# A change to a kernel

A Trainium2 kernel in raw Bass. Each change is traced through the code before it is run; then its result is given, and at the end why.

## The inputs

The reference program's inputs, by name, type and shape:

~~~text
L0_attn_x: float32 [16, 256, 128]
L0_attn_gamma_in: float32 [128]
L0_attn_Wq: float32 [128, 1024]
L0_attn_Wk: float32 [128, 1024]
L0_attn_Wv: float32 [128, 1024]
L0_attn_gnn_w: float32 [2, 64, 64]
L0_attn_gnn_b: float32 [2, 64]
L0_attn_lin_w: float32 [64, 64]
L0_attn_lin_b: float32 [64]
L0_attn_Wo: float32 [1024, 128]
L0_attn_gamma_out: float32 [128]
L0_ffn_norm_weight: float32 [128]
L0_ffn_router_weight: float32 [8, 128]
L0_ffn_gate_up_weight: float32 [8, 704, 128]
L0_ffn_down_weight: float32 [8, 128, 352]
L0_ffn_residual_alpha: float32 []
~~~

## The kernel

This version passes the check below. Parts that the changes do not touch are left out, as marked.

~~~python
from contextlib import ExitStack
import concourse.bass as bass
from concourse import mybir
P = 128
BATCHES, TOKENS, DIM = 16, 256, 128
HEADS, DHEAD = 16, 64
PAIRS = HEADS // 2
TILES = TOKENS // P
HD = HEADS * DHEAD
ALL = BATCHES * TOKENS
EXPERTS, HID = 8, 352
SORTED = BATCHES - 2
KEPT = BATCHES - SORTED
BT = KEPT * TILES
BLOCK = BT * P
CHOICES = 2
SIDE = TILES * CHOICES
ROOM = SORTED * TILES
STEPS = SORTED * SIDE + EXPERTS
UNROLL = 4
GROUPS = STEPS // UNROLL
SLOT_ROWS = (EXPERTS * ROOM + EXPERTS) * P
CLEAR = 8
CHUNKS = [(c, min(P, HID - c)) for c in range(0, HID, P)]
NC = len(CHUNKS)
EPS_LN, EPS_RMS = 1e-5, 1e-6
MASKED = -3.0e38
SCALE = DHEAD ** -0.5
f32, f32r, bf16, u32 = mybir.dt.float32, mybir.dt.float32r, mybir.dt.bfloat16, mybir.dt.uint32
ALU = mybir.AluOpType
ACT = mybir.ActivationFunctionType
X = mybir.AxisListType.X
assert STEPS % UNROLL == 0 and SLOT_ROWS % (CLEAR * P) == 0
class Signal:
    def __init__(self, sem, per):
        self.sem, self.per = sem, per
    def wait(self, engine, turn, k):
        engine.wait_ge(self.sem, turn * self.per + k)
def build_program(nc, x, wq, wk, wv, wvT, gnn_w, gnn_b, lin_wT, lin_b, wo, gamma_in, gamma_out,
                  norm_w, routerT, guT, downT, alpha, slots, out):
    ctx = ExitStack()
    attn = ExitStack()
    def sb(name, shape, dt=f32, where=ctx):
        return where.enter_context(nc.sbuf_tensor(name, shape, dt))
    def sem(name):
        return ctx.enter_context(nc.semaphore(name))
    with ctx:
        bank = [ctx.enter_context(nc.psum_tensor(f"bank{i}", [P, 512], f32)) for i in range(8)]
        x_all = sb("x_all", [P, BATCHES * TILES, DIM])
        y_all = sb("y_all", [P, BATCHES * TILES, DIM])
        ident = sb("ident", [P, P])
        half = sb("half", [P, TILES])
        gout = sb("gout", [P, DIM])
        normw = sb("normw", [P, 1])
        hold = sb("hold", [P, 1])
        rtT = sb("rtT", [P, EXPERTS])
        alph = sb("alph", [P, 1])
        lb = sb("lb", [P, 1])
        gin = sb("gin", [P, 1])
        yb = sb("yb", [P, 1])
        yT = sb("yT", [P, TOKENS])
        zT = sb("zT", [P, TOKENS])
        st4 = sb("st4", [P, TILES, 6])
        mv4 = sb("mv4", [P, TILES, 2])
        ve4 = sb("ve4", [P, TILES])
        rs4 = sb("rs4", [P, TILES])
# ... lines 67 to 105 left out
        sz_hi = sb("sz_hi", [P, 2, P], f32r)
        sz_lo = sb("sz_lo", [P, 2, P], f32r)
        shid = sb("shid", [P, 2, NC * P])
        def at(name, shape, dt=f32):
            return sb(name, shape, dt, attn)
        raw = at("raw", [P, 3, HD])
        wvt = at("wvt", [P, PAIRS, P])
        linT = at("linT", [P, P])
        maskf = at("maskf", [P, P])
        before_f = at("before_f", [P, P])
        w_hi = at("w_hi", [P, 2, HD], f32r)
        w_lo = at("w_lo", [P, 2, HD], f32r)
        v_hi = at("v_hi", [P, HD], f32r)
        v_lo = at("v_lo", [P, HD], f32r)
        vnat = at("vnat", [P, TILES, HD])
        ea = at("ea", [P, 3, 2, P])
        eb = at("eb", [P, 3, 2, 2 * P])
        deg = at("deg", [P, 3, 4, DHEAD])
        qT = at("qT", [P, 2, TOKENS])
        kT = at("kT", [P, 2, 2, TOKENS])
        gt0 = at("gt0", [P, PAIRS, 2, TOKENS])
        gt1 = at("gt1", [P, PAIRS, 2, P])
        gvT = at("gvT", [P, PAIRS, TOKENS])
        vT = at("vT", [P, PAIRS, TOKENS])
        aT = at("aT", [P, PAIRS, TOKENS])
        f1T = at("f1T", [P, 4, TOKENS])
        g1 = at("g1", [P, 2, TILES, P])
        dT = at("dT", [P, TOKENS])
        z1 = at("z1", [P, 2, TOKENS])
        z2 = at("z2", [P, 2, TOKENS])
        f2T = at("f2T", [P, 2, TOKENS])
        wo_sb = at("wo_sb", [P, PAIRS, P])
        gw = at("gw", [P, 2, P])
        gb = at("gb", [P, 2])
        cy_hi = at("cy_hi", [P, P], f32r)
        cy_lo = at("cy_lo", [P, P], f32r)
        lwo = at("lwo", [P, PAIRS, P])
        ident_bf = at("ident_bf", [P, P], bf16)
        mask = at("mask", [P, 2, P], bf16)
        idw = at("idw", [P, 2 * P])
        stat = at("stat", [P, TILES, 6])
# ... lines 147 to 152 left out
        xt_lo = at("xt_lo", [P, TOKENS], f32r)
        nmax = at("nmax", [P, 3, 4])
        ssum = at("ssum", [P, 3, 4])
        den = at("den", [P, 3, 4])
# ... lines 157 to 173 left out
        w_dn = sem("w_dn")
        k_pool, k_dve, k_pe, k_act = sem("k_pool"), sem("k_dve"), sem("k_pe"), sem("k_act")
        d_ln = Signal(sem("d_ln"), 8)
        p_ln = Signal(sem("p_ln"), 2)
# ... lines 178 to 181 left out
        a_v = Signal(sem("a_v"), 4)
        s_qk, a_qk = Signal(sem("s_qk"), PAIRS), Signal(sem("a_qk"), PAIRS)
        s_s = Signal(sem("s_s"), 2 * PAIRS)
        d_max = Signal(sem("d_max"), 2 * PAIRS)
        a_exp = Signal(sem("a_exp"), 2 * PAIRS)
        d_e = Signal(sem("d_e"), PAIRS)
        d_w = Signal(sem("d_w"), PAIRS)
# ... lines 189 to 209 left out
        z_free = Signal(sem("z_free"), 16 * SIDE)
        w_clear, d_tab, k_row, k_eq = sem("w_clear"), sem("d_tab"), sem("k_row"), sem("k_eq")
        w_zin = [Signal(sem(f"w_zin{i}"), 16) for i in range(UNROLL)]
        w_zout = [Signal(sem(f"w_zout{i}"), 16) for i in range(UNROLL)]
        s_tz, a_zh, d_zlo = Signal(sem("s_tz"), 1), Signal(sem("a_zh"), 1), Signal(sem("d_zlo"), 1)
        s_gu, a_silu, d_hid = Signal(sem("s_gu"), 1), Signal(sem("a_silu"), 1), Signal(sem("d_hid"), 1)
        s_ht, a_ht = Signal(sem("s_ht"), 1), Signal(sem("a_ht"), 1)
        s_down, d_zout = Signal(sem("s_down"), 1), Signal(sem("d_zout"), 1)
        d_zt, d_comb = sem("d_zt"), sem("d_comb")
        k_gu = sem("k_gu")
        s_gt, s_up, a_sg, d_h = sem("s_gt"), sem("s_up"), sem("a_sg"), sem("d_h")
        s_dn, d_acc = sem("s_dn"), sem("d_acc")
        w_got = [sem(f"w_got{i}") for i in range(UNROLL)]
        d_fin, w_out = sem("d_fin"), sem("w_out")
        def xt(t):
            return slice(t * P, (t + 1) * P)
        def tokens(b):
            return bass.ds(b * TILES, TILES)
        SMALL_ALL = 17 * 16
        POWERS = (3, 9, 13)
        NORMED = 14
        GAP, ONE_HOT = 3, 7
        TABLES = 11
        LOGITS, PLACES = slice(0, TILES * EXPERTS), slice(0, (SIDE + 1) * EXPERTS)
        KEPT_Z = STEPS - 4
        LATE = 2
        def step(g, i):
            return g * UNROLL + i
        def live(g, i):
            return not isinstance(g, int) or 0 <= step(g, i) < STEPS
        def turn(g, i):
            return g + i // UNROLL, i % UNROLL
        def at_step(g, i):
            return bass.ds(step(g, i), 1)
        block = ctx.enter_context(nc.Block())
        @block.sync
        def _(sp):
# ... lines 247 to 252 left out
            for n, w in enumerate((wq, wk, wv)):
                sp.dma_start(raw[:, n, :], w).then_inc(w_w, 16)
            sp.dma_start(wvt[:, :, :], wvT.rearrange("(g p) d -> p g d", p=P)).then_inc(w_w, 16)
            sp.dma_start(wo_sb[:, :, :], wo.rearrange("(g p) d -> p g d", p=P)).then_inc(w_w, 16)
            sp.wait_ge(k_pool, 1)
            for h in range(2):
                at_ = slice(h * DHEAD, (h + 1) * DHEAD)
                for l in range(2):
                    sp.dma_start(gw[at_, l, at_], gnn_w[l]).then_inc(w_small, 16)
# ... lines 262 to 264 left out
            sp.dma_start(x_all[:, TILES:, :], xv[:, TILES:, :]).then_inc(w_x, 16)
            sp.wait_ge(k_pool, 3)
            for r in range(0, SLOT_ROWS, CLEAR * P):
                sp.dma_start(slots[r:r + CLEAR * P, :].rearrange("(p r) d -> p (r d)", p=P),
                             zero[:, :]).then_inc(w_clear, 16)
            sp.wait_ge(k_dve, 5)
            for c, (at_, n) in enumerate(CHUNKS):
                sp.dma_start(dn[0:n, :, c, :], downT[:, at_:at_ + n, :].rearrange("e p d -> p e d")).then_inc(w_dn, 16)
# ... lines 273 to 276 left out
            def rows_of(regs, g):
                if isinstance(g, int) and not 0 <= g < GROUPS:
                    return None
                sp.load(regs, step_row[0:1, bass.ds(g * UNROLL, UNROLL)])
                return [sp.snap(r, min_val=0, max_val=SLOT_ROWS - P) for r in regs]
            def load(g, i, row):
                if live(g, i - UNROLL):
                    s_tz.wait(sp, step(g, i - UNROLL), 1)
                sp.dma_start(zin[:, i, :], slots[bass.ds(row, P), :]).then_inc(w_zin[i].sem, 16)
            def store(g, i, row):
                d_zout.wait(sp, step(g, i), 1)
                sp.dma_start(slots[bass.ds(row, P), :], zout[:, i, :]).then_inc(w_zout[i].sem, 16)
            def sorted_group(g):
                into, back = rows_of(load_reg, g), rows_of(store_reg, g - LATE)
                for i in range(UNROLL):
                    if into is not None:
                        load(g, i, into[i])
                    if back is not None:
                        store(g - LATE, i, back[i])
# ... lines 296 to 305 left out
            for t in range(0, ROOM, BT):
                sp.wait_ge(d_fin, 2 * (t + BT))
                sp.dma_start(ov[:, t:t + BT, :], x_all[:, t:t + BT, :]).then_inc(w_out, 16)
            sp.wait_ge(d_acc, EXPERTS)
            sp.dma_start(ov[:, ROOM:, :], acc[:, :, :]).then_inc(w_out, 16)
            sp.wait_ge(w_out, 16 * (ROOM // BT + 1))
        @block.gpsimd
        def _(pool):
            nc.gpsimd.memset(gw[:, :, :], 0.0)
            nc.gpsimd.memset(linT[:, :], 0.0).then_inc(k_pool, 1)
            nc.gpsimd.memset(half[:, :], -0.5)
            nc.gpsimd.memset(zero[:, :], 0.0)
            nc.gpsimd.memset(before_f[:, :], 1.0)
            nc.gpsimd.memset(upto[:, :, :], 1.0)
            nc.gpsimd.memset(ones_bf[:, :], 1.0)
            nc.gpsimd.memset(eq_bf[:, :, :], 0.0)
            nc.gpsimd.memset(ident[:, :], 0.0)
            nc.gpsimd.memset(idw[:, :], 0.0)
            nc.gpsimd.memset(maskf[:, :], 0.0)
            nc.gpsimd.memset(kT[:, :, :, :], 0.0).then_inc(k_pool, 1)
            pool.wait_ge(k_pool, 2)
            for m in (ident[:, :], idw[:, P:2 * P]):
                nc.gpsimd.affine_select(out=m, in_=m, compare_op=ALU.not_equal, fill=1.0,
                                        base=0, pattern=[[-1, P]], channel_multiplier=1)
            nc.gpsimd.affine_select(out=maskf[:, :], in_=maskf[:, :], compare_op=ALU.is_ge, fill=MASKED,
                                    base=0, pattern=[[-1, P]], channel_multiplier=1)
            nc.gpsimd.affine_select(out=before_f[:, :], in_=before_f[:, :], compare_op=ALU.is_gt, fill=0.0,
                                    base=0, pattern=[[1, P]], channel_multiplier=-1)
            nc.gpsimd.affine_select(out=upto[:, :, :], in_=upto[:, :, :], compare_op=ALU.is_ge, fill=0.0,
                                    base=0, pattern=[[1, EXPERTS], [-1, EXPERTS]], channel_multiplier=0)
            for o, by in ((iot, 1), (first_row, ROOM * P), (next_row, ROOM * P), (tile_from, P), (step_no, 1)):
                done = nc.gpsimd.iota(o[:, :], pattern=[[by, o.shape[1]]], base=0, channel_multiplier=0,
                                      allow_small_or_imprecise_dtypes=True)
            done.then_inc(k_pool, 1)
            def deviation(b, step, d_step):
                d_ln.wait(pool, b, d_step)
                nc.gpsimd.tensor_tensor(rstd[:, :], ve[:, :], half[:, 0:TILES], ALU.pow).then_inc(p_ln.sem, 1)
            def graph(b, n):
                s = n % 3
                d_w.wait(pool, b, n + 1)
                nc.gpsimd.tensor_tensor(ea[:, s], ea[:, s],
                                        wgt[:, s, 0:2].unsqueeze(2).to_broadcast([P, 2, P]), ALU.mult)
                nc.gpsimd.tensor_tensor(eb[:, s], eb[:, s],
                                        wgt[:, s, 2:4].unsqueeze(2).to_broadcast([P, 2, 2 * P]),
                                        ALU.mult).then_inc(p_g.sem, 1)
                nc.gpsimd.tensor_tensor(deg[:, s], den[:, s, :].unsqueeze(2).to_broadcast([P, 4, DHEAD]),
                                        rs[:, s, :].unsqueeze(2).to_broadcast([P, 4, DHEAD]),
                                        ALU.mult).then_inc(p_deg.sem, 1)
            def token_power(p, i):
                d_st.wait(pool, p, POWERS[i])
                nc.gpsimd.tensor_tensor(rs4[:, :], ve4[:, :], half[:, :], ALU.pow).then_inc(p_st.sem, 1)
            def scatter(p, c):
                nc.gpsimd.indirect_dma_start(slots, bass.IndirectOffsetOnAxis(ap=row_now[:, c:c + 1], axis=0),
                                             z4[:, c % TILES, :], None).then_inc(z_free.sem, 16)
            def phase2(b, before, after):
                if before is not None:
                    token_power(before, 0)
                if after is not None:
                    deviation(after, 0, 3)
                if before is not None:
                    token_power(before, 1)
                if after is not None:
                    deviation(after, 1, 7)
                if before is not None:
                    token_power(before, 2)
            def phase1(b, before):
                for n in range(PAIRS):
                    if before is not None and n == PAIRS - 3:
                        d_pl.wait(pool, before, 6)
                    graph(b, n)
                    if before is not None and n == PAIRS - 3:
                        scatter(before, 0)
                    if before is not None and n >= PAIRS - 3:
                        scatter(before, n - (PAIRS - 4))
                if before is not None:
                    z_free.wait(pool, before, z_free.per)
            deviation(0, 0, 3)
            deviation(0, 1, 7)
            pool.wait_ge(k_dve, 5)
            nc.gpsimd.memset(dn[CHUNKS[-1][1]:P, :, NC - 1, :], 0.0).then_inc(k_pool, 1)
            pool.wait_ge(k_pool, 4)
            phase1(0, None)
            phase2(0, None, 1)
# ... lines 389 to 398 left out
            for q in range(ROOM):
                if q >= UNROLL:
                    pool.wait_ge(d_fin, 2 * (q - UNROLL + 1))
                for r in range(CHOICES):
                    nc.gpsimd.indirect_dma_start(
                        got[:, q % UNROLL, r, :], None, slots,
                        bass.IndirectOffsetOnAxis(ap=row_all[:, q // TILES, r * TILES + q % TILES:][:, 0:1],
                                                  axis=0)).then_inc(w_got[q % UNROLL], 16)
        @block.tensor
        def _(pe):
            def product(o, st, mo, first, last, **more):
                nc_mm = nc.tensor.matmul
                return nc_mm(o, st, mo, start=first, stop=last, **more)
            def product3(o, st_hi, st_lo, mo_hi, mo_lo, first=True, last=True, **more):
                product(o, st_hi, mo_lo, first, False, **more)
                product(o, st_lo, mo_hi, False, False, **more)
                return product(o, st_hi, mo_hi, False, last, **more)
            def prepare_weights():
                pe.wait_ge(k_pool, 3)
                pe.wait_ge(w_w, 5 * 16)
                pe.wait_ge(w_small, SMALL_ALL)
                for g in range(PAIRS):
                    mm = product(bank[2 + g // 4][:, (g % 4) * P:(g % 4 + 1) * P], linT[:, :], wo_sb[:, g, :], True, True)
                mm.then_inc(k_pe, 1)
                for g in range(PAIRS):
                    mm = product(bank[4][:, 0:P], wvt[:, g, :], wo_sb[:, g, :], g == 0, g == PAIRS - 1)
                for g in range(PAIRS):
                    mm = product(bank[5][:, 0:1], wo_sb[:, g, :], lb[:, :], g == 0, g == PAIRS - 1)
                mm.then_inc(k_pe, 1)
            def x_transposed(b):
                d_ln.wait(pe, b, 8)
                for t in range(TILES):
                    mm = nc.tensor.transpose(bank[6][:, xt(t)], xn[:, t, :], ident[:, :])
                mm.then_inc(s_xt.sem, 1)
            def values(b, c, earlier):
                t, h = c // 2, c % 2
                if earlier is not None:
                    (d_z1, a_g1, a_g1, d_z2)[c].wait(pe, earlier, (PAIRS, PAIRS - 1, PAIRS, PAIRS - 1)[c])
                cols = slice(h * 512, (h + 1) * 512)
                product3(bank[1 + c][:, :], xt_hi[:, xt(t)], xt_lo[:, xt(t)],
                         v_hi[:, cols], v_lo[:, cols]).then_inc(s_v.sem, 1)
            def queries_keys(b, n):
                if n == 0:
                    a_xt.wait(pe, b, 1)
                    d_xt.wait(pe, b, 1)
                else:
                    a_qk.wait(pe, b, n)
                cols = slice(n * P, (n + 1) * P)
                product3(bank[0][:, 0:TOKENS], w_hi[:, 0, cols], w_lo[:, 0, cols], xt_hi[:, :], xt_lo[:, :])
                product3(bank[0][:, TOKENS:], w_hi[:, 1, cols], w_lo[:, 1, cols],
                         xt_hi[:, :], xt_lo[:, :]).then_inc(s_qk.sem, 1)
            def scores(b, n):
                a_qk.wait(pe, b, n + 1)
                if n == 0:
                    a_v.wait(pe, b, 2)
                else:
                    a_exp.wait(pe, b, 2 * n - 1)
                q, k = qT[:, n % 2], kT[:, n % 2]
                product(bank[1][:, 0:2 * P], ident_bf[:, :], mask[:, :, :], True, False)
                product(bank[1][:, 0:2 * P], q[:, xt(0)], k[:, :, xt(0)], False, True).then_inc(s_s.sem, 1)
                if n >= 1:
                    a_exp.wait(pe, b, 2 * n)
                sb1 = bank[2][:, :].rearrange("p (h j) -> p h j", h=2)
                product(sb1[:, :, xt(1)], ident_bf[:, :], mask[:, :, :], True, False, skip_group_check=True)
                product(bank[2][:, :], q[:, xt(1)], k[:, :, :], False, True,
                        skip_group_check=True).then_inc(s_s.sem, 1)
            def transposes(b, n):
                s = n % 3
                p_g.wait(pe, b, n + 1)
                if n >= 1:
                    a_gt.wait(pe, b, n)
                else:
                    a_v.wait(pe, b, 4)
                for a in range(2):
                    nc.tensor.transpose(bank[3][:, a * TOKENS:a * TOKENS + P], ea[:, s, a, :], ident[:, :])
                    nc.tensor.transpose(bank[3][:, a * TOKENS + P:(a + 1) * TOKENS], eb[:, s, a, 0:P], ident[:, :])
                for a in range(2):
                    mm = nc.tensor.transpose(bank[4][:, a * P:(a + 1) * P], eb[:, s, a, P:], ident[:, :])
                mm.then_inc(s_t.sem, 1)
            def mixed(o, left, n):
                for tile, moving, cols in ((0, gt0, slice(0, TOKENS)), (1, gt1, slice(P, TOKENS))):
                    for a in range(2):
                        rows = slice(a * DHEAD, (a + 1) * DHEAD)
                        mm = product(o[rows, cols], left(tile, a), moving[:, n, a, :], tile == 0,
                                     tile == 1, skip_group_check=True)
                return mm
            def differences(b, n):
# ... lines 486 to 488 left out
                else:
                    a_d.wait(pe, b, n)
                mixed(bank[5][:, 0:TOKENS], lambda t, a: vnat[:, t, n * P + a * DHEAD:n * P + (a + 1) * DHEAD], n)
                for t in range(TILES):
                    mm = nc.tensor.transpose(bank[5][:, TOKENS + t * P:TOKENS + (t + 1) * P],
                                             vnat[:, t, n * P:(n + 1) * P], ident[:, :])
                mm.then_inc(s_d.sem, 1)
            def degrees(b, n):
                p_deg.wait(pe, b, n + 1)
                if n >= 1:
                    d_a.wait(pe, b, n)
                for t in range(TILES):
                    mm = nc.tensor.transpose(
                        bank[6][:, xt(t)],
                        deg[:, n % 3, 2 * t:2 * t + 2, :].rearrange("p a c -> p (a c)"), ident[:, :])
                mm.then_inc(s_deg.sem, 1)
            def output_natural(b):
                d_yT.wait(pe, b, 1)
                for t in range(TILES):
                    mm = nc.tensor.transpose(bank[7][:, xt(t)], yT[:, xt(t)], ident[:, :])
                mm.then_inc(s_yn.sem, 1)
            def layer1(b, n):
                a_d.wait(pe, b, n + 1)
                if n >= 2:
                    d_z1.wait(pe, b, n - 1)
                product(bank[n % 2][:, 0:TOKENS], gw[:, 0, :], gvT[:, n, :], True, True).then_inc(s_f1.sem, 1)
            def layer2_in(b, n):
                a_f1.wait(pe, b, n + 1)
                if n >= 2:
                    a_g1.wait(pe, b, n - 1)
                for t in range(TILES):
                    mm = product(bank[2 + n % 2][:, xt(t)], f1T[:, n % 4, xt(t)], gw[:, 1, :], True, True)
                mm.then_inc(s_g1.sem, 1)
            def layer2(b, n):
                a_g1.wait(pe, b, n + 1)
                if n >= 2:
                    d_z2.wait(pe, b, n - 1)
                mixed(bank[4 + n % 2][:, 0:TOKENS],
                      lambda t, a: g1[:, n % 2, t, a * DHEAD:(a + 1) * DHEAD], n).then_inc(s_h2.sem, 1)
            def output_start(b, before):
                if before is not None:
                    d_y.wait(pe, before, 1)
                product3(bank[7][:, 0:TOKENS], cy_hi[:, :], cy_lo[:, :], xt_hi[:, :], xt_lo[:, :], last=False)
            def output_graph(b, n):
                a_f2.wait(pe, b, n + 1)
                product(bank[7][:, 0:TOKENS], lwo[:, n, :], f2T[:, n % 2, :], False, False)
            def output_attended(b, pairs):
                if pairs[0] == 0:
                    d_a.wait(pe, b, PAIRS)
                for n in pairs:
                    mm = product(bank[7][:, 0:TOKENS], wo_sb[:, n, :], aT[:, n, :], False, n == PAIRS - 1)
                if n == PAIRS - 1:
                    mm.then_inc(s_y.sem, 1)
            HALVES = (range(0, PAIRS // 2), range(PAIRS // 2, PAIRS))
# ... lines 543 to 601 left out
            def tokens_transposed(p, o):
                d_st.wait(pe, p, NORMED)
                for t in range(TILES):
                    mm = nc.tensor.transpose(o[:, xt(t)], z4[:, t, :], ident[:, :])
                mm.then_inc(s_zt.sem, 1)
            def logits(p, o):
                a_zt.wait(pe, p, 1)
                for t in range(TILES):
                    mm = product(o[:, t * EXPERTS:(t + 1) * EXPERTS], zT[:, xt(t)], rtT[:, :], True, True)
                mm.then_inc(s_lg.sem, 1)
            def places(p):
                d_ch.wait(pe, p, ONE_HOT)
                o = bank[7][:, PLACES].rearrange("p (c e) -> p c e", e=EXPERTS)
                product(o, before_bf[:, :], eq_bf[:, :, :], True, False, skip_group_check=True)
                for c in range(SIDE):
                    mm = product(o[:, c + 1:, :], ones_bf[:, :],
                                 eq_bf[:, c:c + 1, :].to_broadcast([P, SIDE - c, EXPERTS]), False, c == SIDE - 1,
                                 skip_group_check=True)
                mm.then_inc(s_pre.sem, 1)
            expert_reg = [pe.alloc_register(f"expert{i}") for i in range(2 * UNROLL)]
            def load_experts(g):
                first = min(g, 1) if isinstance(g, int) else 1
                n = UNROLL * (1 + first)
                pe.load(expert_reg[:n], step_expert[0:1, bass.ds((g - first) * UNROLL, n)])
                e = [pe.snap(r, min_val=0, max_val=EXPERTS - 1) for r in expert_reg[:n]]
                return {i - first * UNROLL: v for i, v in enumerate(e)}
            def slots_transposed(g, i):
                if not live(g, i):
                    return
                q, s = turn(g, i)
                w_zin[s].wait(pe, q, 16)
                nc.tensor.transpose(bank[4][:, 0:P], zin[:, s, :], ident[:, :]).then_inc(s_tz.sem, 1)
# ... lines 634 to 641 left out
                def half_of(w, part):
                    return w[:, bass.ds(e, 1), part * HID:(part + 1) * HID].rearrange("p o h -> p (o h)")
# ... lines 644 to 649 left out
            def hidden_transposed(g, i):
                if not live(g, i):
                    return
                d_hid.wait(pe, step(g, i), 1)
                if live(g, i - 2):
                    a_ht.wait(pe, step(g, i - 2), 1)
                for c in range(NC):
                    mm = nc.tensor.transpose(bank[5 + i % 2][:, xt(c)], shid[:, i % 2, xt(c)], ident[:, :])
                mm.then_inc(s_ht.sem, 1)
# ... lines 659 to 709 left out
            def gate_up(i):
                e, c = i // NC, i % NC
                at_, n = CHUNKS[c]
                for part, o, done in ((0, bank[i % 2], s_gt), (1, bank[2 + i % 2], s_up)):
                    cols = slice(part * HID + at_, part * HID + at_ + n)
                    if part == 0 and i >= 2:
                        pe.wait_ge(a_sg, i - 1)
# ... lines 717 to 720 left out
            def down(e):
                pe.wait_ge(d_h, (e + 1) * NC)
                if e >= 2:
                    pe.wait_ge(d_acc, e - 1)
                for t in range(BT):
                    for c, (_, n) in enumerate(CHUNKS):
                        mm = product(bank[4 + e % 2][:, xt(t)], hT[0:n, e % 2, c, xt(t)], dn[0:n, e, c, :],
                                     c == 0, c == NC - 1)
                mm.then_inc(s_dn, 1)
# ... lines 730 to 741 left out
            x_transposed(0)
            pe.wait_ge(k_dve, 5)
            queries_keys(0, 0)
            for c in range(4):
# ... lines 746 to 762 left out
        def _(act):
            def copy(o, i, **more):
                return nc.scalar.activation(o, i, ACT.Copy, **more)
            def prepare_weights():
                act.wait_ge(k_pe, 1)
                copy(lwo[:, 0:4, :], bank[2][:, :].rearrange("p (g n) -> p g n", g=4))
                copy(lwo[:, 4:8, :], bank[3][:, :].rearrange("p (g n) -> p g n", g=4))
                act.wait_ge(k_pe, 2)
                copy(yb[:, :], bank[5][:, 0:1]).then_inc(k_act, 1)
            def x_high(b, earlier):
                s_xt.wait(act, b, 1)
                if earlier is not None:
                    s_f1.wait(act, earlier, PAIRS)
                copy(xt_hi[:, :], bank[6][:, 0:TOKENS], scale=gin[:, :]).then_inc(a_xt.sem, 1)
            def values(b, c):
                s_v.wait(act, b, c + 1)
                t, h = c // 2, c % 2
                copy(vnat[:, t, h * 512:(h + 1) * 512], bank[1 + c][:, :]).then_inc(a_v.sem, 1)
            def queries_keys(b, n):
                s_qk.wait(act, b, n + 1)
                copy(qT[:, n % 2, :], bank[0][:, 0:TOKENS])
                for a in range(2):
                    rows = slice(a * DHEAD, (a + 1) * DHEAD)
                    done = copy(kT[rows, n % 2, a, :], bank[0][rows, TOKENS:], scale=SCALE)
                done.then_inc(a_qk.sem, 1)
            def exps(b, n, t):
                d_max.wait(act, b, 2 * n + 1 + t)
                s, width = n % 3, (t + 1) * P
                e = eb if t else ea
                for a in range(2):
                    i = 2 * t + a
                    done = nc.scalar.activation(e[:, s, a, :], bank[1 + t][:, a * width:(a + 1) * width], ACT.Exp,
                                                bias=nmax[:, s, i:i + 1], accum_out=ssum[:, s, i:i + 1])
                done.then_inc(a_exp.sem, 1)
            def graph(b, n):
                s_t.wait(act, b, n + 1)
                copy(gt0[:, n, :, :], bank[3][:, :].rearrange("p (a i) -> p a i", a=2))
                copy(gt1[:, n, :, :], bank[4][:, 0:2 * P].rearrange("p (a i) -> p a i", a=2)).then_inc(a_gt.sem, 1)
            def differences(b, n):
                s_d.wait(act, b, n + 1)
                copy(gvT[:, n, :], bank[5][:, 0:TOKENS])
                copy(vT[:, n, :], bank[5][:, TOKENS:]).then_inc(a_d.sem, 1)
            def gelu1(b, n):
                d_z1.wait(act, b, n + 1)
                nc.scalar.activation(f1T[:, n % 4, :], z1[:, n % 2, :], ACT.Gelu,
                                     bias=gb[:, 0:1]).then_inc(a_f1.sem, 1)
            def layer2_in(b, n):
                s_g1.wait(act, b, n + 1)
                copy(g1[:, n % 2, :, :],
                     bank[2 + n % 2][:, 0:TOKENS].rearrange("p (t d) -> p t d", t=TILES)).then_inc(a_g1.sem, 1)
            def gelu2(b, n):
                d_z2.wait(act, b, n + 1)
                nc.scalar.activation(f2T[:, n % 2, :], z2[:, n % 2, :], ACT.Gelu,
                                     bias=gb[:, 1:2]).then_inc(a_f2.sem, 1)
# ... lines 817 to 848 left out
            def tokens_transposed(p, o):
                s_zt.wait(act, p, 1)
                copy(zT[:, :], o[:, 0:TOKENS], scale=normw[:, :]).then_inc(a_zt.sem, 1)
            def shares_ratio(p):
                d_ch.wait(act, p, GAP)
                nc.scalar.activation(ratio[:, :], gap[:, :], ACT.Exp, scale=-1.0).then_inc(a_ratio.sem, 1)
            def slots_high(g, i):
                if not live(g, i):
                    return
                s_tz.wait(act, step(g, i), 1)
                if live(g, i - 2):
                    s_gu.wait(act, 2 * step(g, i - 2), 2)
                copy(sz_hi[:, i % 2, :], bank[4][:, 0:P], scale=normw[:, :]).then_inc(a_zh.sem, 1)
            def silu(g, i):
                if not live(g, i):
                    return
                s_gu.wait(act, 2 * step(g, i), 1)
                if live(g, i - 2):
                    d_hid.wait(act, step(g, i - 2), 1)
                nc.scalar.activation(ssg[:, i % 2, :], bank[i % 2][:, 0:HID], ACT.Silu).then_inc(a_silu.sem, 1)
            def hidden_transposed(g, i):
                if not live(g, i):
                    return
                s_ht.wait(act, step(g, i), 1)
                if live(g, i - 2):
                    s_down.wait(act, step(g, i - 2), 1)
                copy(shT[:, i % 2, :, :],
                     bank[5 + i % 2][:, 0:NC * P].rearrange("p (c n) -> p c n", c=NC)).then_inc(a_ht.sem, 1)
            def sorted_group(g):
                for i in range(UNROLL):
                    silu(g, i)
                    if isinstance(g, int) and step(g, i) == KEPT_Z:
                        tokens_transposed(BATCHES - 1, bank[4])
                    slots_high(g, i + 2)
                    hidden_transposed(g, i - 1)
                    if isinstance(g, int) and step(g, i) == 4:
                        shares_ratio(BATCHES - 2)
            def sorted_stage():
                slots_high(0, 0)
                slots_high(0, 1)
                for g in range(2):
                    sorted_group(g)
                with act.Fori(2, GROUPS - 1) as g:
                    sorted_group(g)
                sorted_group(GROUPS - 1)
                hidden_transposed(GROUPS, -1)
            def every_expert():
                for i in range(EXPERTS * NC):
                    n = CHUNKS[i % NC][1]
                    act.wait_ge(s_gt, i + 1)
                    if i >= 2:
                        act.wait_ge(d_h, i - 1)
                    nc.scalar.activation(sg[0:n, i % 2, :], bank[i % 2][0:n, :], ACT.Silu).then_inc(a_sg, 1)
            act.wait_ge(w_small, SMALL_ALL)
            act.wait_ge(k_pool, 2)
            prepare_weights()
            x_high(0, None)
# ... lines 906 to 910 left out
            phase1(1)
            with act.Fori(1, BATCHES - 1) as b:
                phase2(b, b - 1, b + 1)
                phase1(b + 1, b - 1)
            phase2(BATCHES - 1, BATCHES - 2, None)
            sorted_stage()
            shares_ratio(BATCHES - 1)
            every_expert()
        @block.vector
        def _(dve):
            V = nc.vector
            def prepare_weights():
                dve.wait_ge(k_pool, 3)
                V.tensor_copy(ident_bf[:, :], ident[:, :])
                V.tensor_copy(before_bf[:, :], before_f[:, :])
                for a in range(2):
                    V.tensor_copy(mask[:, a, :], maskf[:, :])
                dve.wait_ge(w_w, 5 * 16)
                V.tensor_copy(v_hi[:, :], raw[:, 2, :])
                for n in range(2):
                    done = V.tensor_copy(w_hi[:, n, :], raw[:, n, :])
                done.then_inc(k_dve, 1)
                dve.wait_ge(k_dve, 1)
                V.tensor_tensor(v_lo[:, :], raw[:, 2, :], v_hi[:, :].bitcast(f32), ALU.subtract)
                for n in range(2):
                    done = V.tensor_tensor(w_lo[:, n, :], raw[:, n, :], w_hi[:, n, :].bitcast(f32), ALU.subtract)
                done.then_inc(k_dve, 1)
                dve.wait_ge(k_pe, 2)
                V.tensor_copy(cy_hi[:, :], bank[4][:, 0:P]).then_inc(k_dve, 1)
                dve.wait_ge(k_dve, 3)
                V.tensor_tensor(cy_lo[:, :], bank[4][:, 0:P], cy_hi[:, :].bitcast(f32),
                                ALU.subtract).then_inc(k_dve, 1)
                dve.wait_ge(k_act, 1)
                dve.wait_ge(w_small, SMALL_ALL)
                dve.wait_ge(k_dve, 4)
                V.tensor_scalar(alph[:, :], alph[:, :], -0.5, 2.0, ALU.max, ALU.min).then_inc(k_dve, 1)
            def wait_ahead(signal, turn, k):
                signal.wait(dve, turn, k)
                V.memset(hold[:, :], 0.0)
            def stats(b, src, step):
                for t in range(TILES):
                    done = V.bn_stats(stat[:, t, :], src(t))
                done.then_inc(d_ln.sem, 1)
            def aggregate(b, step):
                wait_ahead(d_ln, b, step)
                for t in range(TILES):
                    done = V.bn_aggr(mv_[:, t, :], stat[:, t, :])
                done.then_inc(d_ln.sem, 1)
                d_ln.wait(dve, b, step + 1)
                V.tensor_scalar(ve[:, :], mv_[:, :, 1], EPS_LN, None, ALU.add).then_inc(d_ln.sem, 1)
            def normalise(b, step, power, o, src):
                p_ln.wait(dve, b, power)
                for t in range(TILES):
                    done = V.tensor_scalar(o[:, t, :], src(t), mv_[:, t, 0:1], rstd[:, t:t + 1],
                                           ALU.subtract, ALU.mult)
                done.then_inc(d_ln.sem, 1)
            def x_tile(b):
                return lambda t: x_all[:, bass.ds(b * TILES + t, 1), :].rearrange("p o d -> p (o d)")
            def norm_step(b, i):
                if i == 0:
                    stats(b, x_tile(b), 0)
                if i == 1:
                    aggregate(b, 1)
                if i == 2:
                    normalise(b, 3, 1, xh, x_tile(b))
                if i == 3:
                    wait_ahead(d_ln, b, 4)
                    stats(b, lambda t: xh[:, t, :], 4)
                if i == 4:
                    aggregate(b, 5)
                if i == 5:
                    normalise(b, 7, 2, xn, lambda t: xh[:, t, :])
            def x_low(b):
                a_xt.wait(dve, b, 1)
                V.scalar_tensor_tensor(xt_lo[:, :], bank[6][:, 0:TOKENS], gin[:, :],
                                       xt_hi[:, :].bitcast(f32), ALU.mult, ALU.subtract).then_inc(d_xt.sem, 1)
            def maxima(b, n, t):
                s_s.wait(dve, b, 2 * n + 1 + t)
                width = (t + 1) * P
                V.tensor_reduce(nmax[:, n % 3, 2 * t:2 * t + 2],
                                bank[1 + t][:, 0:2 * width].rearrange("p (a j) -> p a j", a=2), X, ALU.max,
                                negate=True).then_inc(d_max.sem, 1)
            def adjacency(b, n):
                s = n % 3
                a_exp.wait(dve, b, 2 * n + 2)
                V.reciprocal(rs[:, s, :], ssum[:, s, :])
                for a in range(2):
                    V.scalar_tensor_tensor(ea[:, s, a, :], ident[:, :], ssum[:, s, a:a + 1], ea[:, s, a, :],
                                           ALU.mult, ALU.max, accum_out=den[:, s, a:a + 1])
                for a in range(2):
                    done = V.scalar_tensor_tensor(eb[:, s, a, :], idw[:, :], ssum[:, s, 2 + a:3 + a],
                                                  eb[:, s, a, :], ALU.mult, ALU.max,
                                                  accum_out=den[:, s, 2 + a:3 + a])
                done.then_inc(d_e.sem, 1)
                d_e.wait(dve, b, n + 1)
                V.reciprocal(wgt[:, s, :], den[:, s, :]).then_inc(d_w.sem, 1)
            def difference(b, n):
                a_d.wait(dve, b, n + 1)
                V.tensor_tensor(dT[:, :], gvT[:, n, :], vT[:, n, :], ALU.subtract).then_inc(d_d.sem, 1)
            def attended(b, n):
                d_d.wait(dve, b, n + 1)
                s_deg.wait(dve, b, n + 1)
                V.tensor_tensor(aT[:, n, :], bank[6][:, 0:TOKENS], dT[:, :], ALU.mult).then_inc(d_a.sem, 1)
            def output_bias(b):
                s_y.wait(dve, b, 1)
                V.tensor_scalar(yT[:, :], bank[7][:, 0:TOKENS], yb[:, :], None, ALU.add).then_inc(d_yT.sem, 1)
            def output_kept(b):
                s_yn.wait(dve, b, 1)
                V.tensor_copy(y_all[:, tokens(b), :],
                              bank[7][:, 0:TOKENS].rearrange("p (t d) -> p t d", t=TILES)).then_inc(d_y.sem, 1)
            def phase1(b, before, tokens_of=None):
                for n in range(PAIRS + 2):
                    if 0 <= n - 1 < PAIRS:
                        adjacency(b, n - 1)
                    if n >= 3:
                        difference(b, n - 3)
                    if n < PAIRS:
                        maxima(b, n, 0)
                    if n >= 3:
                        attended(b, n - 3)
                    if n < PAIRS:
                        maxima(b, n, 1)
                    if n == 2 and before is not None:
                        output_bias(before)
                    if n == 3 and before is not None:
                        output_kept(before)
                    if tokens_of is not None:
                        routing(tokens_of, n)
                    if n >= PAIRS:
                        layer1_out(b, n - PAIRS)
                        if before is not None:
                            norm_tokens(before, n - PAIRS)
                difference(b, PAIRS - 1)
                attended(b, PAIRS - 1)
            def layer1_out(b, n):
                s_f1.wait(dve, b, n + 1)
                V.tensor_tensor(z1[:, n % 2, :], bank[n % 2][:, 0:TOKENS], vT[:, n, :], ALU.add).then_inc(d_z1.sem, 1)
            def layer2_out(b, n):
                s_h2.wait(dve, b, n + 1)
                V.tensor_tensor(z2[:, n % 2, :], bank[4 + n % 2][:, 0:TOKENS], f1T[:, n % 4, :],
                                ALU.add).then_inc(d_z2.sem, 1)
# ... lines 1052 to 1066 left out
            NORM_STEPS = ((2, 3), (4, 5), (6,), (7, 8), (9, 10), (), (11,), ())
            def split_gate_up(e):
                dve.wait_ge(w_gu[e % 2], 16 * (e // 2 + 1))
                V.tensor_copy(gu_hi[:, e, :], raw_gu[:, e % 2, :]).then_inc(k_gu, 1)
                dve.wait_ge(k_gu, 2 * e + 1)
                V.tensor_tensor(gu_lo[:, e, :], raw_gu[:, e % 2, :], gu_hi[:, e, :].bitcast(f32),
                                ALU.subtract).then_inc(k_gu, 1)
            class Steps:
                def __init__(self, steps, turn, n):
                    self.steps, self.turn, self.n = steps, turn, n
                def done(self, ins):
                    self.n += 1
                    ins.then_inc(self.steps.sem, 1)
                def ready(self):
                    self.steps.wait(dve, self.turn, self.n)
                def ready_ahead(self):
                    wait_ahead(self.steps, self.turn, self.n)
# ... lines 1084 to 1086 left out
                def tile(whole, t):
                    return whole[:, bass.ds(p * TILES + t, 1), :].rearrange("p o d -> p (o d)")
                def moments(src, s):
                    if s.n:
                        s.ready_ahead()
                    for t in range(TILES):
                        last = V.bn_stats(st4[:, t, :], tile(src, t))
                    s.done(last)
                def variances(s):
                    s.ready_ahead()
                    for t in range(TILES):
                        last = V.bn_aggr(mv4[:, t, :], st4[:, t, :])
                    s.done(last)
                    s.ready()
                    s.done(V.tensor_scalar(ve4[:, :], mv4[:, :, 1], EPS_LN, None, ALU.add))
                def normalised(src, s, power):
                    p_st.wait(dve, p, power)
                    for t in range(TILES):
                        last = V.tensor_scalar(t4[:, t, :], tile(src, t), mv4[:, t, 0:1], rs4[:, t:t + 1],
                                               ALU.subtract, ALU.mult)
                    s.done(last)
# ... lines 1108 to 1178 left out
                    def w(r):
                        return share[:, bass.ds(p, 1), r, :].rearrange("p o t -> p (o t)")
# ... lines 1181 to 1206 left out
            def routing(p, n):
                if n in (1, 2):
                    choose(p, n - 1, bank[6])
                if n == 3:
                    choose(p, 2)
                if n == 5:
                    place_tokens(p)
            def step_table(i):
                each = [P, STEPS, EXPERTS]
                def then(ins):
                    ins.then_inc(d_tab, 1)
# ... lines 1218 to 1251 left out
            def slots_low(g, i):
                if not live(g, i):
                    return
                a_zh.wait(dve, step(g, i), 1)
                V.scalar_tensor_tensor(sz_lo[:, i % 2, :], bank[4][:, 0:P], normw[:, :],
                                       sz_hi[:, i % 2, :].bitcast(f32), ALU.mult, ALU.subtract).then_inc(d_zlo.sem, 1)
            def sorted_hidden(g, i):
                if not live(g, i):
                    return
                s_gu.wait(dve, 2 * step(g, i), 2)
                a_silu.wait(dve, step(g, i), 1)
                if live(g, i - 2):
                    s_ht.wait(dve, step(g, i - 2), 1)
                V.tensor_tensor(shid[:, i % 2, 0:HID], bank[2 + i % 2][:, 0:HID], ssg[:, i % 2, :],
                                ALU.mult).then_inc(d_hid.sem, 1)
            def slots_out(g, i):
                if not live(g, i):
                    return
                q, s = turn(g, i)
                s_down.wait(dve, step(g, i), 1)
                if live(g, i - UNROLL):
                    w_zout[s].wait(dve, q, 0)
                V.tensor_copy(zout[:, s, :], bank[7][:, 0:DIM]).then_inc(d_zout.sem, 1)
            def kept_split(p):
                m = p - SORTED
                cols = slice(m * TOKENS, (m + 1) * TOKENS)
                a_zt.wait(dve, p, 1)
                V.tensor_copy(zt[:, 0, cols], zT[:, :]).then_inc(d_zt, 1)
                dve.wait_ge(d_zt, 2 * m + 1)
                V.tensor_tensor(zt[:, 1, cols], zT[:, :], zt[:, 0, cols].bitcast(f32), ALU.subtract).then_inc(d_zt, 1)
            def kept_weights(p):
                m = p - SORTED
                d_ch.wait(dve, p, d_ch.per)
                for r in range(CHOICES):
                    last = V.tensor_tensor(eq[:, r, :, :], eq[:, r, :, :],
                                           share[:, p, r, :].unsqueeze(2).to_broadcast([P, TILES, EXPERTS]), ALU.mult)
                last.then_inc(k_eq, 1)
                dve.wait_ge(k_eq, m + 1)
                V.tensor_tensor(comb[:, m * TILES:(m + 1) * TILES, :], eq[:, 0, :, :], eq[:, 1, :, :],
                                ALU.add).then_inc(d_comb, 1)
# ... lines 1292 to 1334 left out
            def hidden(i):
                e, c = i // NC, i % NC
                n = CHUNKS[c][1]
                dve.wait_ge(a_sg, i + 1)
                dve.wait_ge(s_up, i + 1)
                if c == 0 and e >= 2:
                    dve.wait_ge(s_dn, e - 1)
                V.tensor_tensor(hT[0:n, e % 2, c, :], bank[2 + i % 2][0:n, :], sg[0:n, i % 2, :],
                                ALU.mult).then_inc(d_h, 1)
            def add_expert(e):
                dve.wait_ge(s_dn, e + 1)
                if e > 0:
                    dve.wait_ge(d_acc, e)
                for t in range(BT):
                    src = x_all[:, ROOM + t, :] if e == 0 else acc[:, t, :]
                    last = V.scalar_tensor_tensor(acc[:, t, :], bank[4 + e % 2][:, xt(t)], comb[:, t, e:e + 1], src,
                                                  ALU.mult, ALU.add)
                last.then_inc(d_acc, 1)
            def finish(q):
                dve.wait_ge(w_got[q % UNROLL], 2 * 16 * (q // UNROLL + 1))
                b, t = q // TILES, q % TILES
                for r in range(CHOICES):
                    if r > 0:
                        dve.wait_ge(d_fin, 2 * q + r)
                    V.scalar_tensor_tensor(x_all[:, q, :], got[:, q % UNROLL, r, :], share[:, b, r, t:t + 1],
                                           x_all[:, q, :], ALU.mult, ALU.add).then_inc(d_fin, 1)
            def every_expert():
                q = 0
# ... lines 1363 to 1389 left out
def kernel(**inputs):
# ... lines 1391 to 1403 left out
    args = {n: nc.dram_tensor(f"in_{n}", v.shape, f32, kind="ExternalInput").ap() for n, v in given.items()}
    slots = nc.dram_tensor("slots", (SLOT_ROWS, DIM), f32, kind="Internal").ap()
    out = nc.dram_tensor("out", (ALL, DIM), f32, kind="ExternalOutput").ap()
# ... lines 1407 to 1410 left out
~~~

## The check

Each version is built for the chip and then run in the instruction-level simulator with its race detector on. The run must end, and the outputs must be finite and agree with the reference within bounds. A version can fail by a data race, a semaphore race, a deadlock, NaN or inf, wrong values, a read of memory that it has not written, or a refusal by the build. The simulator fills memory that was never written with NaN and refuses most reads of bytes that still belong to an earlier tile.

## Change 1, to the kernel above

~~~diff
--- before.py
+++ after.py
@@ -45,7 +45,8 @@
     def sem(name):
         return ctx.enter_context(nc.semaphore(name))
     with ctx:
-        bank = [ctx.enter_context(nc.psum_tensor(f"bank{i}", [P, 512], f32)) for i in range(8)]
+        banks = ctx.enter_context(nc.psum_tensor("bank", [P, 8, 512], f32))
+        bank = [banks[:, i, :] for i in range(8)]
         x_all = sb("x_all", [P, BATCHES * TILES, DIM])
         y_all = sb("y_all", [P, BATCHES * TILES, DIM])
         ident = sb("ident", [P, P])
@@ -121,8 +122,7 @@
         ea = at("ea", [P, 3, 2, P])
         eb = at("eb", [P, 3, 2, 2 * P])
         deg = at("deg", [P, 3, 4, DHEAD])
-        qT = at("qT", [P, 2, TOKENS])
-        kT = at("kT", [P, 2, 2, TOKENS])
+        qk = at("qk", [P, 2, 2 * TOKENS])
         gt0 = at("gt0", [P, PAIRS, 2, TOKENS])
         gt1 = at("gt1", [P, PAIRS, 2, P])
         gvT = at("gvT", [P, PAIRS, TOKENS])
@@ -225,6 +225,7 @@
             return slice(t * P, (t + 1) * P)
         def tokens(b):
             return bass.ds(b * TILES, TILES)
+        SCORES = (slice(0, P), slice(P, 3 * P))
         SMALL_ALL = 17 * 16
         POWERS = (3, 9, 13)
         NORMED = 14
@@ -321,8 +322,7 @@
             nc.gpsimd.memset(eq_bf[:, :, :], 0.0)
             nc.gpsimd.memset(ident[:, :], 0.0)
             nc.gpsimd.memset(idw[:, :], 0.0)
-            nc.gpsimd.memset(maskf[:, :], 0.0)
-            nc.gpsimd.memset(kT[:, :, :, :], 0.0).then_inc(k_pool, 1)
+            nc.gpsimd.memset(maskf[:, :], 0.0).then_inc(k_pool, 1)
             pool.wait_ge(k_pool, 2)
             for m in (ident[:, :], idw[:, P:2 * P]):
                 nc.gpsimd.affine_select(out=m, in_=m, compare_op=ALU.not_equal, fill=1.0,
@@ -452,16 +452,17 @@
                 if n == 0:
                     a_v.wait(pe, b, 2)
                 else:
-                    a_exp.wait(pe, b, 2 * n - 1)
-                q, k = qT[:, n % 2], kT[:, n % 2]
-                product(bank[1][:, 0:2 * P], ident_bf[:, :], mask[:, :, :], True, False)
-                product(bank[1][:, 0:2 * P], q[:, xt(0)], k[:, :, xt(0)], False, True).then_inc(s_s.sem, 1)
-                if n >= 1:
                     a_exp.wait(pe, b, 2 * n)
-                sb1 = bank[2][:, :].rearrange("p (h j) -> p h j", h=2)
-                product(sb1[:, :, xt(1)], ident_bf[:, :], mask[:, :, :], True, False, skip_group_check=True)
-                product(bank[2][:, :], q[:, xt(1)], k[:, :, :], False, True,
-                        skip_group_check=True).then_inc(s_s.sem, 1)
+                q, k = qk[:, n % 2, 0:TOKENS], qk[:, n % 2, TOKENS:]
+                for a in range(2):
+                    diagonal = bank[1 + a].rearrange("p (t j) -> p t j", t=2)[:, :, 0:P]
+                    product(diagonal, ident_bf[:, :], mask[:, :, :], True, False, skip_group_check=True)
+                for t in range(TILES):
+                    for a in range(2):
+                        rows = slice(a * DHEAD, (a + 1) * DHEAD)
+                        mm = product(bank[1 + a][:, SCORES[t]], q[rows, xt(t)], k[rows, 0:(t + 1) * P], False, True,
+                                     skip_group_check=True)
+                    mm.then_inc(s_s.sem, 1)
             def transposes(b, n):
                 s = n % 3
                 p_g.wait(pe, b, n + 1)
@@ -780,18 +781,14 @@
                 copy(vnat[:, t, h * 512:(h + 1) * 512], bank[1 + c][:, :]).then_inc(a_v.sem, 1)
             def queries_keys(b, n):
                 s_qk.wait(act, b, n + 1)
-                copy(qT[:, n % 2, :], bank[0][:, 0:TOKENS])
-                for a in range(2):
-                    rows = slice(a * DHEAD, (a + 1) * DHEAD)
-                    done = copy(kT[rows, n % 2, a, :], bank[0][rows, TOKENS:], scale=SCALE)
-                done.then_inc(a_qk.sem, 1)
+                copy(qk[:, n % 2, :], bank[0][:, :]).then_inc(a_qk.sem, 1)
             def exps(b, n, t):
                 d_max.wait(act, b, 2 * n + 1 + t)
-                s, width = n % 3, (t + 1) * P
+                s = n % 3
                 e = eb if t else ea
                 for a in range(2):
                     i = 2 * t + a
-                    done = nc.scalar.activation(e[:, s, a, :], bank[1 + t][:, a * width:(a + 1) * width], ACT.Exp,
+                    done = nc.scalar.activation(e[:, s, a, :], bank[1 + a][:, SCORES[t]], ACT.Exp,
                                                 bias=nmax[:, s, i:i + 1], accum_out=ssum[:, s, i:i + 1])
                 done.then_inc(a_exp.sem, 1)
             def graph(b, n):
@@ -927,14 +924,13 @@
                     V.tensor_copy(mask[:, a, :], maskf[:, :])
                 dve.wait_ge(w_w, 5 * 16)
                 V.tensor_copy(v_hi[:, :], raw[:, 2, :])
-                for n in range(2):
-                    done = V.tensor_copy(w_hi[:, n, :], raw[:, n, :])
-                done.then_inc(k_dve, 1)
+                V.tensor_copy(w_hi[:, 0, :], raw[:, 0, :])
+                V.tensor_scalar(w_hi[:, 1, :], raw[:, 1, :], SCALE, None, ALU.mult).then_inc(k_dve, 1)
                 dve.wait_ge(k_dve, 1)
                 V.tensor_tensor(v_lo[:, :], raw[:, 2, :], v_hi[:, :].bitcast(f32), ALU.subtract)
-                for n in range(2):
-                    done = V.tensor_tensor(w_lo[:, n, :], raw[:, n, :], w_hi[:, n, :].bitcast(f32), ALU.subtract)
-                done.then_inc(k_dve, 1)
+                V.tensor_tensor(w_lo[:, 0, :], raw[:, 0, :], w_hi[:, 0, :].bitcast(f32), ALU.subtract)
+                V.scalar_tensor_tensor(w_lo[:, 1, :], raw[:, 1, :], SCALE, w_hi[:, 1, :].bitcast(f32),
+                                       ALU.mult, ALU.subtract).then_inc(k_dve, 1)
                 dve.wait_ge(k_pe, 2)
                 V.tensor_copy(cy_hi[:, :], bank[4][:, 0:P]).then_inc(k_dve, 1)
                 dve.wait_ge(k_dve, 3)
@@ -986,9 +982,7 @@
                                        xt_hi[:, :].bitcast(f32), ALU.mult, ALU.subtract).then_inc(d_xt.sem, 1)
             def maxima(b, n, t):
                 s_s.wait(dve, b, 2 * n + 1 + t)
-                width = (t + 1) * P
-                V.tensor_reduce(nmax[:, n % 3, 2 * t:2 * t + 2],
-                                bank[1 + t][:, 0:2 * width].rearrange("p (a j) -> p a j", a=2), X, ALU.max,
+                V.tensor_reduce(nmax[:, n % 3, 2 * t:2 * t + 2], banks[:, 1:3, SCORES[t]], X, ALU.max,
                                 negate=True).then_inc(d_max.sem, 1)
             def adjacency(b, n):
                 s = n % 3
~~~

### Trace

1. The hunks in order.
 - PSUM: eight `bank{i}` tensors become one `banks` [P, 8, 512], and `bank[i]` is a view of 2 KiB at index i.
 - SBUF: `qT` [P,2,256] and `kT` [P,2,2,256] become `qk` [P,2,512].
 - A new constant `SCORES` = cols 0:128 and 128:384.
 - Pool: the `kT` memset goes, and the `k_pool` increment moves to the `maskf` memset.
 - PE `scores`: head a goes to bank 1+a and tile t to `SCORES[t]`. The first wait is `a_exp` 2n, the second wait goes, and there are still two `s_s` increments.
 - ACT `queries_keys`: one copy of bank 0. ACT `exps` reads `bank[1 + a][:, SCORES[t]]`.
 - DVE `prepare_weights`: the wk halves are scaled by SCALE.
 - DVE `maxima` reads `banks[:, 1:3, SCORES[t]]`.

2. PSUM tensor. 8 × 512 × 4 bytes = 16 KiB per partition, which is all of PSUM, as before. Index i is the i-th 2 KiB bank. Uses such as `bank[6][:, xt(t)]` and `bank[0][:, 0:TOKENS]` slice the 2-D view the same way. Closed.

3. SBUF space. qT took 2048 bytes and kT 4096, while qk takes 4096. The total shrinks, so no sum is needed.

4. Pool. The increments of `k_pool` are still 1 at `linT`, 2 at `maskf` and 3 at the last iota. Is the missing zero fill of kT needed? The old matmul contracted 128 rows against a key block padded with zeros for the other head. The new one takes `q[rows, ...]` and `k[rows, ...]` with rows 0:64 or 64:128, so no padding is read. ACT's copy of the whole bank 0 writes every byte of `qk[:, n % 2, :]` before `a_qk` n+1. Closed by `copy(qk[:, n % 2, :], bank[0][:, :])`.

5. Scale. SCALE = 64^-0.5 = 0.125. w_hi[1] = round(0.125·wk) and w_lo[1] = 0.125·wk − w_hi[1], so high plus low is the scaled key weight. The `raw` tile is fp32 and the outputs are f32r as before. `k_dve` gets one increment at each of the same two points, and the second pair stands behind `dve.wait_ge(k_dve, 1)`. The key scale at the copy is gone, so it is applied once. Closed.

6. Mask columns. `bank[1 + a].rearrange("p (t j) -> p t j", t=2)[:, :, 0:P]` gives cols 0:128 and 256:384. Tile 1 lies in 128:384, with keys 0..127 at 128:256 and keys 128..255 at 256:384. Both diagonal blocks are therefore the masked ones, and `mask` [P, 2, P] fits.

7. Accumulation bits. The mask product has start=True, which clears the bank's bits and sets those of 0:128 and 256:384. The query-key product of t=0 adds at 0:128. That of t=1 overwrites at 128:256, where the bit is clear, and adds at 256:384. There is one start per bank, so no group loses its bits. Values are right.

8. Row tiles. Head 0 uses rows 0:64 and writes bank 1. Head 1 uses rows 64:128 and writes bank 2. The Trainium skill's "PSUM" page forbids different row tiles from writing one bank at once. Here each row tile has its own bank, and the mask products use all rows. Both operands start at partition 0 or 64, which is legal. Closed for PE against PE.

9. WAR on banks 1 and 2 between pairs. At n=0, `a_v` 2 means ACT has emptied banks 1 and 2 (c = 0, 1). At n=1 the wait is `a_exp` 2, the second exp group of pair 0, which reads both banks and follows both maxima through `d_max`. At n=7 it is `a_exp` 14, the same. Closed by `a_exp.wait(pe, b, 2 * n)`. Later users such as layer1 into bank 1 wait for `a_d`; the full order of PE's phases is partly left out, and no wait was taken from them.

10. Inside one pair: is anything reading banks 1 and 2 while PE still writes them? Pair n=0, b=0. PE issues mask into bank 1, mask into bank 2, q·k t=0 into bank 1 cols 0:128, q·k t=0 into bank 2 cols 0:128 with `s_s` to 1, then q·k t=1 into bank 1 cols 128:384 and into bank 2 cols 128:384 with `s_s` to 2. PE has no wait between `s_s` = 1 and the t=1 products.

11. DVE runs `maxima(b, 0, 0)`: `s_s.wait(dve, b, 1)` and then a reduce of `banks[:, 1:3, 0:128]`, on all 128 partitions. It may start as soon as `s_s` is 1, just when PE streams t=1 into bank 1 and then bank 2, all 128 partitions. The bytes are disjoint (0:128 against 128:384), but banks and quadrants are the same. The skill's "PSUM" page says that a TensorE write and a VectorE read in one bank × quadrant collide even at disjoint columns, that hardware does not arbitrate, and that colliding reads return wrong data.

12. Does some other line order them? DVE's reduce for t=0 waits only for `s_s` 2n+1, and PE's t=1 products need only `a_qk` and `a_exp` 2n, both met already. `d_max` is waited for by ACT, not by PE. At a middle pair n=4 the values are `s_s` 9 for DVE and `a_exp` 8 for PE, again with no link. At n=7 they are 15 and 14. Before the change tile 0 had bank 1 alone and tile 1 bank 2 alone, with the reader of bank 1 apart from the writer of bank 2. The regrouping by head removed that separation.

13. A second pair of the same kind: after `d_max` 1, ACT `exps(b, 0, 0)` reads bank 1 and then bank 2 at cols 0:128. DVE `maxima(b, 0, 1)` needs only `s_s` 2 and reads banks 1 and 2 at 128:384. ACT may also meet PE's t=1 writes, since neither waits for the other. Reads against reads count as a collision by the same page.

14. Semaphore counts: `s_s` rises by 2 per pair (16 per batch), `d_max` by 2, `a_exp` by 2, `a_qk` by 1. All match their Signals, and PE's wait for `a_exp` 2n depends on `s_s` of the earlier pair, not of its own. No deadlock and no semaphore race appears. `qk` slots alternate by n % 2 as qT and kT did; the PE phase order that protects them is left out and its waits are unchanged.

15. Weighing. The arithmetic, shapes, bits and counts hold. What remains is an unordered use of banks 1 and 2 by PE (t=1) and DVE (t=0), from the first pair of the first batch. The two become ready together, so overlap is expected on ordinary timing, and it is reached before any output. The forecast is a PSUM bank conflict.

Verdict before the run: it fails with a data race (chance of passing: 8 in 100).

### Result

The version failed with a data race.

~~~text
PsumBankConflict: PSUM bank conflict (core 0): DVE READ(bank) and the earlier PE WRITE(bank) both use PSUM bank 1, partitions 0-31, and nothing orders them: the earlier instruction is PE instruction #55 and engine DVE is only synchronized with PE instructions through #54.
Prior Instruction I-853 :  PE Matmult out=[dt.float32@bank_set+640:[[4096, 128], [1, 256]]] in=[dt.float32@qk_set+256:[[1024, 64], [1, 256]], dt.float32@qk_set+128:[[1024, 64], [1, 128]]] start_tensor_calc=False stop_tensor_calc=True tile_size=(64, 128) tile_position=(0, 0) 
Current Instruction I-4442 : DVE TensorReduce wait:S[s_s]>=1 out=[dt.float32@nmax_set:[[12, 128], [1, 2]]] in=[dt.float32@bank_set+512:[[4096, 128], [512, 2], [1, 128]]] op=AluOpType.max axis=AxisListType.X negate=True  update:S[d_max]++1
~~~

## Trying a fix

Step 11 found this: #55, head 0's t=1 product into bank 1, meets the t=0 TensorReduce, which `s_s` 1 orders only after #54. Step 13's reads collide too. Both maxima must follow `s_s` 2n+2, and both exps `d_max` 2n+2; adjacent reductions avoid dependence on `attended`.

~~~diff
--- before.py
+++ after.py
@@ -784,5 +784,5 @@
                 copy(qk[:, n % 2, :], bank[0][:, :]).then_inc(a_qk.sem, 1)
             def exps(b, n, t):
-                d_max.wait(act, b, 2 * n + 1 + t)
+                d_max.wait(act, b, 2 * n + 2)
                 s = n % 3
                 e = eb if t else ea
@@ -981,8 +981,9 @@
                 V.scalar_tensor_tensor(xt_lo[:, :], bank[6][:, 0:TOKENS], gin[:, :],
                                        xt_hi[:, :].bitcast(f32), ALU.mult, ALU.subtract).then_inc(d_xt.sem, 1)
-            def maxima(b, n, t):
-                s_s.wait(dve, b, 2 * n + 1 + t)
-                V.tensor_reduce(nmax[:, n % 3, 2 * t:2 * t + 2], banks[:, 1:3, SCORES[t]], X, ALU.max,
-                                negate=True).then_inc(d_max.sem, 1)
+            def maxima(b, n):
+                s_s.wait(dve, b, 2 * n + 2)
+                for t in range(TILES):
+                    V.tensor_reduce(nmax[:, n % 3, 2 * t:2 * t + 2], banks[:, 1:3, SCORES[t]], X, ALU.max,
+                                    negate=True).then_inc(d_max.sem, 1)
             def adjacency(b, n):
                 s = n % 3
@@ -1020,9 +1021,7 @@
                         difference(b, n - 3)
                     if n < PAIRS:
-                        maxima(b, n, 0)
+                        maxima(b, n)
                     if n >= 3:
                         attended(b, n - 3)
-                    if n < PAIRS:
-                        maxima(b, n, 1)
                     if n == 2 and before is not None:
                         output_bias(before)
~~~

Banks 1 and 2 now pass from PE to DVE to ACT, and `a_exp` 2n returns them to PE. Semaphore totals and storage are unchanged. PE has no wait between its two `s_s` increments, and DVE none between its reductions, so the stronger waits add no cycle. The remaining risk is a second fault, likely at `layer1` into bank 1, because `exps(b, n, 1)` now reads that bank and the phase order is left out. Chance of passing: 80 in 100.

The patched version passed the check.

The run confirms that the handover from PE to DVE to ACT passes without a conflict and without deadlock; the patched version was not run on a chip. The patch cures the fault. It gives up the overlap of the t=0 reduce with the t=1 products and of the t=0 exps with the t=1 reduce. No run tested the `exps` hunk alone. The forecast's "`a_exp` 2n returns them to PE" fails at n=0, where PE waits for `a_v` 2.

## Why change 1 failed

The deciding rule is on the Trainium skill's "PSUM" page and in the message: a TensorE write and a VectorE read may not use one bank × quadrant together, whatever the columns. Before the change, tile 0 had bank 1 and tile 1 bank 2, so a reader released by the first `s_s` increment stayed out of the bank still being written. A chip would be harmed when the accesses overlap: by that page nothing arbitrates, the run ends with status 1004, and colliding reads mostly get wrong data.

The trace in hindsight. The forecast for the change was right. Steps 10 to 12 decided it: no wait between `s_s` = 1 and the t=1 products, and a DVE reduce released by `s_s` 1.

Step 12 is false for n=0, where it says "PE's t=1 products need only `a_qk` and `a_exp` 2n": that branch waits for `a_v` 2, as step 9 has it. The finding is unchanged, since `a_v` orders nothing against the reduce.

The second fault, in step 13 (ACT with DVE or PE in banks 1 and 2), was not reached by the failing run. The patched version lacks it, because `exps` waits for `d_max` at `2 * n + 2`. Its pass supports steps 2 to 8 in the simulator only. Steps 9 and 14 left PE's phase order open because those lines are left out; the patched version passed with that order as it stands.

To carry over. When a change regroups PSUM results so that two separately signalled parts share a bank, check that waits order every two accesses to it by different engines, reads against reads included, one way or the other. Judge by bank and quadrant rather than by column.
